# A change to a kernel

A Trainium2 kernel in Tile. Each change is traced through the code before it is run; then its result is given, and at the end why.

## The inputs

The reference program's inputs, by name, type and shape:

~~~text
L0_attn_hidden_states: float32 [8, 256, 128]
L0_attn_Wq: float32 [256, 128]
L0_attn_Wk: float32 [256, 128]
L0_attn_Wv: float32 [1024, 128]
L0_attn_Wo: float32 [128, 1024]
L0_attn_g_weight: float32 [64]
L0_ffn_gate_w: float32 [2, 128]
L0_ffn_w1: float32 [2, 128, 512]
L0_ffn_b1: float32 [2, 512]
L0_ffn_w2: float32 [2, 512, 128]
L0_ffn_b2: float32 [2, 128]
L0_ffn_sw1: float32 [128, 512]
L0_ffn_sb1: float32 [512]
L0_ffn_sw2: float32 [512, 128]
L0_ffn_sb2: float32 [128]
L1_attn_W_qkv: float32 [128, 384]
L1_attn_W_o: float32 [128, 128]
L1_ffn_Wg: float32 [8, 128]
L1_ffn_W1: float32 [8, 256, 128]
L1_ffn_W2: float32 [8, 256, 128]
L1_ffn_W3: float32 [8, 128, 256]
~~~

## The kernel

This version passes the check below. Parts that the changes do not touch are left out, as marked.

~~~python
import math
from contextlib import ExitStack
import numpy as np
import concourse.bass as bass
import concourse.tile as tile
from concourse import mybir
from concourse.masks import make_identity
from concourse._compat import with_exitstack
F32 = mybir.dt.float32
BF16 = mybir.dt.bfloat16
I32 = mybir.dt.int32
AF = mybir.ActivationFunctionType
ALU = mybir.AluOpType
AX = mybir.AxisListType
P = 128
B, T, D = 8, 256, 128
NT = B * T // P
TG = 4
NG = NT // TG
GW = TG * P
NH = 16
FD = 16
HD = 64
DH = 8
HID = 512
E, F = 8, 256
NFC = E * F // P
SN = 2 * TG + E - 1
SW = D + 2
SC = 3 * P
NEG = -1e30
LN_EPS = 1e-5
RMS_EPS = 1e-5
HEADS = [8 * f + 2 * i + j for f in range(2) for j in range(2) for i in range(4)]
# ... lines 35 to 83 left out
):
    nc = tc.nc
    early = ExitStack()
    dram = ctx.enter_context(tc.tile_pool(name="dram", bufs=1, space=bass.MemoryType.DRAM))
    cpool = ctx.enter_context(tc.tile_pool(name="const", bufs=1))
    xpool = ctx.enter_context(tc.tile_pool(name="x", bufs=6))
    gpool = ctx.enter_context(tc.tile_pool(name="group", bufs=2))
    hpool = ctx.enter_context(tc.tile_pool(name="hidden", bufs=4))
    spool = ctx.enter_context(tc.tile_pool(name="stat", bufs=4))
    first = ExitStack()
    w0pool = first.enter_context(tc.tile_pool(name="first", bufs=1, side="right"))
    layer0 = ExitStack()
    wpool = layer0.enter_context(tc.tile_pool(name="work", bufs=3))
    lpool = layer0.enter_context(tc.tile_pool(name="layer0", bufs=2))
    ps_a = early.enter_context(tc.tile_pool(name="ps_a", bufs=2, space=bass.MemoryType.PSUM))
    ps_m = early.enter_context(tc.tile_pool(name="ps_m", bufs=2, space=bass.MemoryType.PSUM))
    def m_bank(name):
        return ps_m.tile([P, 512], F32, tag="m", name=name)
    turns = [m_bank, m_bank]
    def bank(name):
        f = turns.pop(0)
        turns.append(f)
        return f(name)
    def load(src, cols, name, eng, pool=cpool):
        t = pool.tile([src.shape[0], cols], F32, tag=name, name=name, bufs=1)
        eng.dma_start(t, src)
        return t
    def load_x(g):
        t = xpool.tile([P, TG, D], F32, tag="x", name=f"x0_{g}")
        nc.sync.dma_start(
            t, x[g * GW : (g + 1) * GW, :].rearrange("(t p) d -> p t d", p=P)
        )
        return t
    def load_xt(g):
        t = lpool.tile([P, GW], F32, tag="xt", name=f"xt_{g}", bufs=NG)
        nc.sync.dma_start(t, xt[:, g * GW : (g + 1) * GW])
        return t
# ... lines 121 to 125 left out
    wo_raw = hpool.tile([P, 8 * D], F32, tag="hid", name="wo_raw")
# ... lines 127 to 137 left out
    ident = cpool.tile([P, P], F32, tag="ident", name="ident")
    make_identity(nc, ident)
    ident_bf = cpool.tile([P, P], BF16, tag="ident_bf", name="ident_bf")
    nc.vector.tensor_copy(ident_bf, ident)
    def blocks(name, inside, outside, lower):
        t = wpool.tile([P, SC], F32, tag="at", name=name)
# ... lines 144 to 155 left out
    causal = lpool.tile([P, 2 * P], F32, tag="causal", name="causal", bufs=1)
# ... lines 157 to 160 left out
    mask = cpool.tile([P, 4 * P], BF16, tag="mask", name="mask")
    for j in range(4):
        nc.vector.tensor_copy(mask[:, j * P : (j + 1) * P], neg[:, 0:P])
    before = cpool.tile([P, P], BF16, tag="before", name="before")
# ... lines 165 to 174 left out
    ones_bf = cpool.tile([P, P], BF16, tag="ones_bf", name="ones_bf")
    nc.gpsimd.memset(ones_bf, 1.0)
    slots = [
        dram.tile([SN * P, SW], F32, tag=f"slots{g}", name=f"slots{g}") for g in range(NG)
    ]
    answers = [
        dram.tile([2 * GW, D], F32, tag=f"answers{g}", name=f"answers{g}") for g in range(NG)
    ]
    empty = cpool.tile([P, SW], F32, tag="empty", name="empty")
    nc.gpsimd.memset(empty, 0.0)
    nc.gpsimd.memset(empty[:, D + 1 : D + 2], 1e6)
    for t in slots:
        nc.sync.dma_start(
            t.rearrange("(t p) w -> p t w", p=P),
            empty.unsqueeze(1).broadcast_to([P, SN, SW]),
        )
    def column(name, value):
        t = cpool.tile([P, 1], F32, tag=name, name=name)
        nc.gpsimd.memset(t, value)
        return t
# ... lines 195 to 197 left out
    wo_sb = lpool.tile([P, 8, D], F32, tag="wo", name="wo_sb", bufs=1)
# ... lines 199 to 201 left out
    ones3 = cpool.tile([3, 1], F32, tag="ones3", name="ones3")
    nc.gpsimd.memset(ones3, 1.0)
    b2col = cpool.tile([P, 1], F32, tag="b2col", name="b2col")
    gcol = cpool.tile([P, 1], F32, tag="gcol", name="gcol")
    gdiff = cpool.tile([P, P], F32, tag="gdiff", name="gdiff")
    def network_constants():
        pb = bank("pb")
        nc.tensor.matmul(pb[:, 0:1], b2_sb, ones3, start=True, stop=True)
        nc.vector.tensor_copy(b2col, pb[:, 0:1])
        nc.vector.tensor_sub(gcol, sml[:, S_GW : S_GW + 1], sml[:, S_GW + 1 : S_GW + 2])
        nc.vector.tensor_copy(gdiff, gcol.broadcast_to([P, P]))
    def transposed(src, name, eng, pbank=None, dst=None):
        pt = (pbank or bank)(f"pt_{name}")
        for t in range(TG):
            nc.tensor.transpose(pt[:, t * P : (t + 1) * P], src[:, t, :], ident)
        if dst is None:
            dst = gpool.tile([P, GW], F32, tag="xT", name=f"xT_{name}")
        if eng is nc.scalar:
            nc.scalar.copy(dst, pt)
        else:
            nc.vector.tensor_copy(dst, pt)
        return dst
    def layernorm(r, name, y=None):
        return scaled_rows(r, name, spreads(r, name), y)
    def spreads(r, name):
        n = r.shape[1]
        mv = spool.tile([P, n, 2], F32, tag="mv", name=f"mv_{name}")
        for t in range(n):
            st = spool.tile([P, 6], F32, tag="bn", name=f"bn_{name}_{t}")
            nc.vector.bn_stats(st, r[:, t, :])
            nc.vector.bn_aggr(mv[:, t, :], st)
        sd = spool.tile([P, n], F32, tag="sd", name=f"sd_{name}")
        nc.scalar.activation(sd, mv[:, :, 1], AF.Sqrt, bias=eps_ln)
        rs = spool.tile([P, n], F32, tag="rs", name=f"rs_{name}")
        nc.vector.reciprocal(rs, sd)
        return mv, rs
    def scaled_rows(r, name, spread, y=None):
        mv, rs = spread
        n = r.shape[1]
        if y is None:
            y = xpool.tile([P, n, D], F32, tag="x", name=f"x_{name}")
        for t in range(n):
            nc.vector.tensor_scalar(
                y[:, t, :],
                r[:, t, :],
                mv[:, t, 0:1],
                rs[:, t : t + 1],
                ALU.subtract,
                ALU.mult,
            )
        return y
    SQ_SCALE = 0.25 * math.sqrt(0.5)
    def attention0():
        two = cst[:, C_TWO : C_TWO + 32]
        sel = cst[:, C_SEL : C_SEL + P]
        xsum = spool.tile([P, B], F32, tag="xsum", name="xsum", bufs=1)
        vsum = spool.tile([P, 8, B], F32, tag="vsum", name="vsum", bufs=1)
        rsT = [
            lpool.tile([P, 512], F32, tag=f"rsT{i}", name=f"rsT{i}", bufs=1) for i in range(2)
# ... lines 261 to 264 left out
        def project(g):
            xT = xts[g]
            qTs[g] = lpool.tile([P, 2, GW], F32, tag="qT", name=f"qT_{g}")
            kTs[g] = gpool.tile([P, 4, GW], F32, tag="kT", name=f"kT_{g}")
            vs[g] = [
                hpool.tile([P, 2, NH * HD], F32, tag="hid", name=f"v_{g}_{s}") for s in range(2)
            ]
            def queries(f):
                pq = bank(f"pq_{g}_{f}")
                nc.tensor.matmul(
                    pq, wqk_sb[:, f * P : (f + 1) * P], xT, start=True, stop=True
                )
                nc.scalar.copy(qTs[g][:, f, :], pq)
            def keys(f):
                pk = bank(f"pk_{g}_{f}")
                nc.tensor.matmul(
                    pk, wqk_sb[:, (2 + f) * P : (3 + f) * P], xT, start=True, stop=True
                )
                for j in range(2):
                    nc.vector.tensor_scalar_mul(
                        kTs[g][:, 2 * f + j, :], pk, cst[:, C_M2 + j : C_M2 + j + 1]
                    )
            def values(t, hf):
                pv = bank(f"pv_{g}_{t}_{hf}")
                w = slice(hf * 512, (hf + 1) * 512)
                nc.tensor.matmul(
                    pv, xT[:, t * P : (t + 1) * P], wv_sb[:, w], start=True, stop=True
                )
                nc.scalar.copy(vs[g][t // 2][:, t % 2, w], pv)
# ... lines 294 to 318 left out
        def scores(n):
# ... lines 320 to 322 left out
            ps = ps_q.tile([P, 4, 512], F32, tag="q", name=f"s_{n}")
# ... lines 324 to 340 left out
            at = wpool.tile([P, 4, SC], F32, tag="at", name=f"at_{n}")
# ... lines 342 to 351 left out
        def attend0(n):
            b, s = n // 4, n % 4
            at, v = ats.pop(n), vs[b // 2][b % 2]
            py = ps_a.tile([P, 2, 2, P], F32, tag="a", name=f"py_{n}")
# ... lines 356 to 377 left out
            y = lpool.tile([P, 2, 2, P], F32, tag="y", name=f"y_{n}", bufs=11)
# ... lines 379 to 384 left out
            y2 = lpool.tile([P, 512], F32, tag="y2", name=f"y2_{n}", bufs=4)
# ... lines 386 to 388 left out
        def norms(b):
# ... lines 390 to 394 left out
            st = lpool.tile([P, 512], F32, tag="st", name=f"st_{b}", bufs=1)
            nc.vector.transpose(st, pm)
            sd = spool.tile([P, 16, 2], F32, tag="sdr", name=f"sdr_{b}")
# ... lines 398 to 406 left out
            rs = lpool.tile([P, 512], F32, tag="rs", name=f"rs_{b}", bufs=1)
            nc.vector.transpose(rs, rt)
            rs0[b] = rs
        def spread(b):
            rows = dram.tile([2, 4, 512], F32, tag="norms", name=f"nr_{b}", bufs=2)
            t = lpool.tile([P, 4, 512], F32, tag="bc", name=f"bc_{b}")
            for j in range(2):
                nc.sync.dma_start(rows[j], rs0[b][j:P:32, :])
            for j in range(2):
                nc.sync.dma_start(
                    t[j * HD : (j + 1) * HD], rows[j : j + 1].broadcast_to([HD, 4, 512])
                )
            for s in range(4):
                rs0[b, s] = t[:, s, :]
        def scaled(b, s):
            if b == B - 1:
                pb = bank(f"pbc_{b}{s}")
                r = slice(32 * s, 32 * s + 32)
                nc.tensor.matmul(pb, sel[r, :], rs0[b][r, :], start=True, stop=True)
            else:
                pb = rs0[b, s]
            yn = ys.pop(4 * b + s)
            nc.vector.tensor_mul(yn, yn, pb)
            ys[b, s] = yn.rearrange("p (c t) -> p c t", c=2)
        def outputs(b, q):
# ... lines 432 to 443 left out
            if t == 0:
                rs0["r", g] = gpool.tile([P, TG, D], F32, tag="r", name=f"r0_{g}")
# ... lines 446 to 449 left out
        def drain():
            t = [hpool.tile([P, 4, GW], F32, tag="hid", name=f"f0_{i}") for i in range(2)]
# ... lines 452 to 454 left out
            def buf(name, _):
                if name in at:
                    return at[name]
                used["hq"] += 1
                return ring[used["hq"] % 4]
            def pbank(_):
                if not ps:
                    ps.append(ps_q.tile([P, 4, 512], F32, tag="q", name="pf0"))
                used["ps"] += 1
                return ps[0][:, used["ps"] % 3, :]
# ... lines 465 to 509 left out
    def ffn0(g, buf, pbank, obank, even):
        got, hq = {}, {}
        def turn():
            got["x"] = transposed(xs[g], f"f{g}", nc.scalar)
        def split():
            pd = bank(f"pd_{g}")
            nc.tensor.matmul(pd, gdiff, got["x"], start=True, stop=True)
            got[0] = buf("x0T", g)
            nc.vector.scalar_tensor_tensor(
                got[0], pd, 0.0, got["x"], ALU.is_ge, ALU.mult
            )
            got[1] = buf("x1T", g)
            nc.gpsimd.tensor_sub(got[1], got["x"], got[0])
# ... lines 523 to 538 left out
        def down(n):
            k = (8 + n) % 12
            if n == 0:
                got["o"] = obank(f"pf_{g}")
            nc.tensor.matmul(
                got["o"],
                w2_sb[:, k * P : (k + 1) * P],
                hq.pop(n),
                start=(n == 0),
                stop=(n == 11),
            )
        def back():
            got["y"] = buf("hq", f"{g}_y")
            nc.scalar.activation(got["y"], got["o"], AF.Identity, bias=b2col)
        def ended():
            pt = pbank(f"pb_{g}")
            for t in range(TG):
                w = slice(t * P, (t + 1) * P)
                nc.tensor.transpose(pt[:, w], got["y"][:, w], ident)
            r = got["r"] = gpool.tile([P, TG, D], F32, tag="r", name=f"r1_{g}")
            nc.vector.tensor_add(r, pt.rearrange("p (t d) -> p t d", t=TG), xs[g])
            got["s"] = spreads(r, f"f{g}")
        def normed():
            xs[g] = scaled_rows(got["r"], f"f{g}", got["s"])
# ... lines 563 to 566 left out
    def in_line(lists):
        out = lists[0][:4]
        for i, pieces in enumerate(lists):
            body, ends = pieces[4:-2], pieces[-2:]
            if i + 1 < len(lists):
                after = lists[i + 1]
                body = body[:-4] + after[0:1] + body[-4:] + after[1:3]
                ends = ends[:1] + after[3:4] + ends[1:]
            out += body + ends
        return out
    def mid(name, g):
        return midpool.tile(
            [P, GW], F32, tag=name, name=f"{name}_{g}", bufs=3 if name == "hq" else 1
        )
    def o_bank(name):
        return ps_o.tile([P, 512], F32, tag="o", name=name)
    def a_bank(name):
        return ps_a.tile([P, 2, T], F32, tag="a", name=name).rearrange("p a t -> p (a t)")
    def q_bank(name):
        return ps_q.tile([P, 2, 512], F32, tag="q", name=name)[:, 0, :]
    def mid_done():
        nonlocal mpool
        mid_pools.close()
        first.close()
        mpool = ctx.enter_context(tc.tile_pool(name="layer2", bufs=2, side="right", reuse_waits="tile"))
        turns.append(o_bank)
    slot, later = [0], None
    def second_half():
        fixed, queue = {}, []
        def at(s, *piece):
            fixed.setdefault(s, []).append(piece)
# ... lines 598 to 601 left out
        maxima = [
            lpool.tile([P, 2, P], F32, tag=f"mx{i}", name=f"mx{i}", bufs=1) for i in range(2)
# ... lines 604 to 607 left out
        for i in range(2):
            t = lpool.tile([P, TG, NH, 32], F32, tag=f"vaug{i}", name=f"vaug{i}", bufs=1)
# ... lines 610 to 612 left out
        def pairs(name):
            return [
                ps_q.tile([P, 2, 512], F32, tag="q", name=f"{name}_{h}") for h in range(2)
            ]
        def inputs(g):
            rot = {}
            def turn():
                rot["x"] = transposed(xs[g], f"b{g}", nc.scalar)
                qT = lpool.tile([P, 2, GW], F32, tag="rq", name=f"rq_{g}")
                kT = gpool.tile([P, 4, GW], F32, tag="kT", name=f"kr_{g}")
                state[g] = qT, kT, vaug[g % 2]
            def rotated(n, part):
# ... lines 625 to 629 left out
                t = lpool.tile([P, 2, T], F32, tag="part", name=f"part_{g}_{n}{part}")
# ... lines 631 to 639 left out
                if part == 1:
                    full = lpool.tile([P, GW], F32, tag="rk", name=f"rk_{g}_{n}", bufs=1)
# ... lines 642 to 646 left out
                qT, kT, _ = state[g]
                if n == 0:
                    for j, rows_kept in enumerate((high, low)):
                        nc.scalar.activation(qT[:, j, :], rot[0], AF.Copy, scale=rows_kept)
                else:
                    for j in range(4):
                        nc.scalar.activation(
                            kT[:, j, :],
                            rot[1],
                            AF.Identity,
                            scale=cst[:, C_M4 + j : C_M4 + j + 1],
                            bias=cst[:, C_ONE + j : C_ONE + j + 1],
                        )
            def values():
                pv = bank(f"pw_{g}")
                for t in range(TG):
                    nc.tensor.matmul(
                        pv[:, t * P : (t + 1) * P],
                        rot["x"][:, t * P : (t + 1) * P],
                        wqkv_sb[:, 2 * P : 3 * P],
                        start=True,
                        stop=True,
                    )
                nc.scalar.copy(
                    vaug[g % 2][:, :, :, 0:DH].rearrange("p t h d -> p (t h) d"),
                    pv.rearrange("p (n d) -> p n d", d=DH),
                )
            s = 12 * g - 12
            at(s, turn)
            for n in range(2):
                at(s + 1 + 2 * n, rotated, 1 - n, 0)
                at(s + 1 + 2 * n, rotated, 1 - n, 1)
                at(s + 2 + 2 * n, masked, 1 - n)
            at(s + 6, values)
        def largest(b, part):
            qT, kT, _ = state[b // 2]
            c = (b % 2) * T
            ps = pairs(f"sa_{b}{part}")
            js = slice(0, 4) if part == 0 else slice(2 * part - 2, 2 * part)
            n_low = (3, 2, 1)[part]
            q = slice(c, c + P) if part == 0 else slice(c + P, c + T)
            k = slice(c, c + P) if part == 0 else slice(c, c + T)
            for i, r in enumerate(rows):
                o = ps[i // 2][:, i % 2, :]
                nc.tensor.matmul(
                    o.rearrange("p (j k) -> p j k", j=js.stop - js.start)[:, :n_low, :],
                    qT[r, 0, q],
                    kT[r, js.start : js.start + n_low, k],
                    start=True,
                    stop=False,
                )
            for i, r in enumerate(rows):
                if part == 1:
                    break
                o = ps[i // 2][:, i % 2, :]
                nc.tensor.matmul(
                    o.rearrange("p (j k) -> p j k", j=js.stop - js.start)[:, n_low, :],
                    qT[r, 1, q],
                    kT[r, 3, k],
                    start=False,
                    stop=False,
                )
            for i in range(4):
                o = ps[i // 2][:, i % 2, :]
                if part == 0:
                    nc.tensor.matmul(o, ident_bf, mask, start=False, stop=True)
                else:
                    nc.tensor.matmul(
                        o.rearrange("p (j k) -> p j k", j=2)[:, :, P : 2 * P],
                        ident_bf,
                        mask[:, 0 : 2 * P].rearrange("p (j k) -> p j k", j=2),
                        start=False,
                        stop=True,
                    )
            mx = maxima[b % 2][:, min(part, 1), :].rearrange("p (i r) -> p i r", r=32)
            for h in range(2):
                nc.vector.tensor_reduce(
                    mx[:, 2 * h : 2 * h + 2, 3 * js.start : 3 * js.stop - 2 : 3],
                    ps[h].rearrange("p i (j k) -> p i j k", j=js.stop - js.start),
                    AX.X,
                    ALU.max,
                    negate=True,
                )
        def turn_maxima(b):
            pt = bank(f"pmx_{b}")
            for q in range(2):
                nc.tensor.transpose(pt[:, q * P : (q + 1) * P], maxima[b % 2][:, q, :], ident)
            qT, c = state[b // 2][0], (b % 2) * T
            qms[b] = lpool.tile([P, 2, T], F32, tag="qm", name=f"qm_{b}")
            for j, rows_free in enumerate((low, high)):
                nc.vector.scalar_tensor_tensor(
                    qms[b][:, j, :],
                    pt[:, :T],
                    rows_free,
                    qT[:, j, c : c + T],
                    ALU.mult,
                    ALU.add,
                )
        def weights(b, part):
            kT = state[b // 2][1]
            c = (b % 2) * T
            ps = pairs(f"sb_{b}{part}")
            n = 2 if part < 2 else 4
            k = slice(c, c + P) if part < 2 else slice(c + P, c + T)
            q = slice(0, T) if part < 2 else slice(P, T)
            wd = T if part < 2 else P
            for jj in range(n):
                j = jj + (2 * part if part < 2 else 0)
                for i, r in enumerate(rows):
                    nc.tensor.matmul(
                        ps[i // 2][:, i % 2, jj * wd : (jj + 1) * wd],
                        kT[r, j, k],
                        qms[b][r, j // 3, q],
                        start=True,
                        stop=True,
                    )
            pr = hpool.tile([P, 4, 512], F32, tag="hid", name=f"pr_{b}{part}")
            for h in range(2):
                w = pr[:, 2 * h : 2 * h + 2, :]
                nc.scalar.activation(w, ps[h], AF.Exp)
                d = w.rearrange("p i (j q) -> p (i j) q", q=wd)[:, :, 0:P]
                last = nc.gpsimd.affine_select(
                    out=d,
                    in_=d,
                    compare_op=ALU.is_ge,
                    fill=0.0,
                    base=0,
                    pattern=[[0, 2 * n], [1, P]],
                    channel_multiplier=-1,
                )
            prs[b, part] = pr
            return last
        def attend1(b, j):
            va = state[b // 2][2]
            t, jp, jj = 2 * (b % 2), j // 2, j % 2
            if jj == 0:
                pas[b] = ps_a.tile([P, 2, T], F32, tag="a", name=f"pa_{b}{jp}")
            pa = pas[b]
            for m in range(2):
                for i, r in enumerate(rows):
                    nc.tensor.matmul(
                        pa[r, jj, :] if m == 0 else pa[r, jj, P:T],
                        va[:, t + m, 4 * i + j, :],
                        prs[b, jp][:, i, jj * T : (jj + 1) * T]
                        if m == 0
                        else prs[b, 2][:, i, j * P : (j + 1) * P],
                        start=(m == 0),
                        stop=(m == 1),
                    )
            if j == 0:
                ysb[b] = lpool.tile([P, 4, T], F32, tag="ya", name=f"ya_{b}", bufs=1)
            if jj == 1:
                nc.scalar.copy(ysb[b][:, 2 * jp : 2 * jp + 2, :], pa)
        def turned(b, q):
            pt = bank(f"pyt_{b}{q}")
            for j in range(4):
                nc.tensor.transpose(
                    pt[:, j * P : (j + 1) * P], ysb[b][:, j, q * P : (q + 1) * P], ident
                )
            heads = pt.rearrange("p (n r) -> p n r", r=32)
            den = spool.tile([P, NH, 1], F32, tag="den", name=f"den_{b}{q}")
            nc.vector.reciprocal(den, heads[:, :, DH : DH + 1])
            if q == 0:
                aug[b] = lpool.tile([P, 2, D], F32, tag="y1", name=f"y1_{b}")
            nc.vector.tensor_mul(
                aug[b][:, q, :].rearrange("p (n d) -> p n d", d=DH),
                heads[:, :, 0:DH],
                den.broadcast_to([P, NH, DH]),
            )
        def back1(b):
            y = aug.pop(b)
            pt = bank(f"pyu_{b}")
            for q in range(2):
                nc.tensor.transpose(pt[:, q * P : (q + 1) * P], y[:, q, :], ident)
            yTs[b] = lpool.tile([P, T], F32, tag="y1T", name=f"y1T_{b}")
            nc.scalar.copy(yTs[b], pt[:, :T])
        def ended1(b):
            g, s = b // 2, b % 2
            yT = yTs.pop(b)
            po = bank(f"pz_{b}")
            for q in range(2):
                nc.tensor.matmul(
                    po[:, q * P : (q + 1) * P],
                    yT[:, q * P : (q + 1) * P],
                    wo1_sb,
                    start=True,
                    stop=True,
                )
            if s == 0:
                rs[g] = gpool.tile([P, TG, D], F32, tag="r", name=f"r2_{g}")
            nc.vector.tensor_add(
                rs[g][:, 2 * s : 2 * s + 2, :],
                po[:, : 2 * P].rearrange("p (q d) -> p q d", q=2),
                xs[g][:, 2 * s : 2 * s + 2, :],
            )
            if s == 1:
                at(6 * (b + 2) + 4, normed1, g, spreads(rs[g], f"b{g}"))
        def normed1(g, spread):
            pay = [
                route.tile([P, TG, SW], F32, tag=f"pay{r}", name=f"pay{g}{r}") for r in range(2)
            ]
            xs[g] = scaled_rows(rs[g], f"b{g}", spread, pay[0][:, :, 0:D])
            nc.scalar.copy(pay[1][:, :, 0:D], xs[g])
            routed(g, pay, 12 * g + 22)
        nets, slot_is = {}, {}
        def routed(g, pay, s):
            turn, scores, chances, count, places = gates(g, xs[g], pay)
            def placed():
                slot_is[g], nets[g] = places()
            late = g == NG - 1
            for i, piece in zip((1, 2, 3, 4, 5) if late else (2, 3, 4, 5, 7), (turn, scores, count, placed, chances)):
                at(s + i, piece)
            for t in range(TG):
                at(s + (6 + t // 2 if late else 8 + t), sent, g, pay, t)
            at(s + (9 if late else 12), begun, g)
        def sent(g, pay, t):
            for r in range(2):
                i = nc.gpsimd.indirect_dma_start(
                    out=slots[g],
                    out_offset=bass.IndirectOffsetOnAxis(
                        ap=slot_is[g][:, t, r : r + 1], axis=0
                    ),
                    in_=pay[r][:, t, :],
                    in_offset=None,
                )
                apart(i, f"slots{g}")
        def begun(g):
            pieces = networks(g, nets[g])
            i = max(len(queue) - 8, 0)
            queue[i:i] = pieces[:2]
            queue.extend(pieces[2:] if i else [(None,)] * 4 + pieces[2:])
        for g in range(NG):
            inputs(g)
        for b in range(B):
            at(6 * (b + 1) + 5, turned, b, 0)
            at(6 * (b + 1) + 5, turned, b, 1)
            at(6 * (b + 2) + 2, back1, b)
            at(6 * (b + 2) + 3, ended1, b)
        queue += in_line(
            [ffn0(g, mid, bank, o_bank, lambda _: slot[0] % 2 == 0) for g in range(1, NG)]
        )
        s = -14
        while s < 6 * B or fixed or queue:
            slot[0] = s
            b, k = s // 6, s % 6
            if s == FREE:
                mid_done()
            if s == LATE:
                turns.extend([a_bank, q_bank, q_bank])
            if 0 <= b < B:
                if k == 0:
                    turn_maxima(b)
            if k % 2 == 0 and 0 <= b + 1 < B:
                largest(b + 1, k // 2)
            if k % 2 == 1 and 0 <= b < B:
                weights(b, k // 2)
            for f, *a in fixed.pop(s, ()):
                f(*a)
            n, left = 0, len(queue)
            if s < FREE and left:
                ends = [i for i, f in enumerate(queue) if f[0].__name__ == "normed"]
                n = -(-(ends[0] + 1) // (12 * (NG - len(ends)) - 13 - s))
            elif s < LATE:
                n = 2 - s % 2
            elif s < LAST:
                n = -(-left // (LAST - s))
            else:
                n = 6
            for _ in range(min(n, len(queue))):
                f, *a = queue.pop(0)
                if f is not None:
                    f(*a)
            if 1 <= k <= 4 and 0 <= b - 1 < B:
                attend1(b - 1, k - 1)
            s += 1
    def gates(g, x3, pay):
        got = {}
        def turn():
            dst = route.tile([P, GW], F32, tag="gT", name=f"gT_{g}", bufs=1)
            got["xT"] = transposed(x3, f"g{g}", nc.scalar, dst=dst)
        def scores():
            pg = bank(f"pe_{g}")
            for t in range(TG):
                nc.tensor.matmul(
                    pg[:, E * t : E * (t + 1)],
                    got["xT"][:, t * P : (t + 1) * P],
                    sml[:, S_WG : S_WG + E],
                    start=True,
                    stop=True,
                )
            got["ranks"] = ranks(g, pg)
        def count():
            got["counts"] = counts(g, got["ranks"][2])
        return (
            turn,
            scores,
            lambda: chances(g, *got["ranks"], pay),
            count,
            lambda: places(g, got["counts"], got["ranks"][3]),
        )
    def ranks(g, pg):
        s = spool.tile([P, TG, E], F32, tag="gs", name=f"gs_{g}")
        nc.vector.tensor_copy(s.rearrange("p t e -> p (t e)"), pg[:, : E * TG])
        shape = [P, TG, E, E]
        other = s.unsqueeze(2).broadcast_to(shape)
        own = s.unsqueeze(3).broadcast_to(shape)
        gt = spool.tile(shape, F32, tag="gt", name=f"gt_{g}", bufs=1)
        nc.vector.tensor_tensor(gt, other, own, ALU.is_gt)
        ge = spool.tile(shape, F32, tag="ge", name=f"ge_{g}", bufs=1)
        nc.vector.tensor_tensor(ge, other, own, ALU.is_ge)
        ge_f = ge.rearrange("p t a b -> p t (a b)")
        nc.vector.tensor_mul(
            ge_f,
            ge_f,
            cst[:, C_TRI : C_TRI + E * E].unsqueeze(1).broadcast_to([P, TG, E * E]),
        )
        nc.vector.tensor_max(gt, gt, ge)
        rank = spool.tile([P, TG, E], F32, tag="rank", name=f"rank_{g}")
        nc.vector.tensor_reduce(rank, gt, AX.X, ALU.add)
        chosen = route.tile([P, TG + 1, E], BF16, tag="chosen", name=f"chosen_{g}")
        nc.gpsimd.memset(chosen[:, TG, :], 0.0)
        nc.vector.tensor_single_scalar(chosen[:, 0:TG, :], rank, 2.0, op=ALU.is_lt)
        ranked = route.tile([P, TG, 2, E], F32, tag="ranked", name=f"ranked_{g}")
        for n in range(2):
            nc.vector.tensor_single_scalar(ranked[:, :, n, :], rank, float(n), op=ALU.is_equal)
        return s, rank, chosen, ranked
    def chances(g, s, rank, chosen, ranked, pay):
        top = spool.tile([P, TG, 1], F32, tag="top", name=f"top_{g}")
        nc.vector.tensor_reduce(top, s, AX.X, ALU.max)
        nc.vector.tensor_sub(s, s, top.broadcast_to([P, TG, E]))
        ex = spool.tile([P, TG, E], F32, tag="ex", name=f"ex_{g}")
        nc.scalar.activation(ex, s, AF.Exp)
        num = spool.tile([P, TG, E], F32, tag="num", name=f"num_{g}")
        nc.vector.scalar_tensor_tensor(num, rank, 2.0, ex, ALU.is_lt, ALU.mult)
        den = spool.tile([P, TG, 1], F32, tag="gden", name=f"gden_{g}")
        nc.vector.tensor_reduce(den, num, AX.X, ALU.add)
        rec = spool.tile([P, TG, 1], F32, tag="grec", name=f"grec_{g}")
        nc.vector.reciprocal(rec, den)
        gt = spool.tile([P, TG, E], F32, tag="gate", name=f"gate_{g}")
        nc.vector.tensor_mul(gt, num, rec.broadcast_to([P, TG, E]))
        w = spool.tile([P, TG, 2, E], F32, tag="gw", name=f"gw_{g}")
        nc.vector.tensor_mul(w, ranked, gt.unsqueeze(2).broadcast_to([P, TG, 2, E]))
        for n in range(2):
            nc.vector.tensor_reduce(pay[n][:, :, D : D + 1], w[:, :, n, :], AX.X, ALU.add)
            nc.vector.tensor_copy(
                pay[n][:, :, D + 1], cst[:, C_DEST + n : C_DEST + 2 * TG : 2]
            )
    def counts(g, chosen):
        n = TG
        pc = bank(f"pc1_{g}")
        pcv = pc[:, : E * (n + 1)].rearrange("p (t e) -> p t e", e=E)
        nc.tensor.matmul(
            pc[:, : E * (n + 1)],
            before,
            chosen.rearrange("p t e -> p (t e)"),
            start=True,
            stop=False,
        )
        for t in range(n):
            nc.tensor.matmul(
                pcv[:, t + 1 :, :],
                ones_bf,
                chosen[:, t : t + 1, :].broadcast_to([P, n - t, E]),
                start=False,
                stop=(t == n - 1),
            )
        return pcv
    def places(g, pcv, ranked):
        n = TG
        cnt = spool.tile([P, n + 1, E], F32, tag="cnt", name=f"cnt_{g}", bufs=1)
        nc.vector.tensor_copy(cnt, pcv)
        q = spool.tile([P, E, n], F32, tag="cq", name=f"cq_{g}", bufs=1)
        nc.vector.tensor_tensor(
            q,
            cnt[:, n, :].unsqueeze(2).broadcast_to([P, E, n]),
            cst[:, C_FULL : C_FULL + n].unsqueeze(1).broadcast_to([P, E, n]),
            ALU.is_gt,
        )
        tiles = spool.tile([P, E], F32, tag="tiles", name=f"tiles_{g}", bufs=1)
        nc.vector.tensor_reduce(tiles, q, AX.X, ALU.add)
        w = spool.tile([P, E, E], F32, tag="cw", name=f"cw_{g}", bufs=1)
        nc.vector.tensor_tensor(
            w,
            tiles.unsqueeze(1).broadcast_to([P, E, E]),
            cst[:, C_TRI : C_TRI + E * E].rearrange("p (a b) -> p a b", a=E),
            ALU.mult,
        )
        base = spool.tile([P, E], F32, tag="base", name=f"base_{g}", bufs=1)
        nc.vector.tensor_reduce(base, w, AX.X, ALU.add)
        place = spool.tile([P, n, E], F32, tag="place", name=f"place_{g}", bufs=1)
        nc.vector.scalar_tensor_tensor(
            place,
            base.unsqueeze(1).broadcast_to([P, n, E]),
            float(P),
            cnt[:, 0:n, :],
            ALU.mult,
            ALU.add,
        )
        pick2 = spool.tile([P, n, 2, E], F32, tag="pick2", name=f"pick2_{g}", bufs=1)
        nc.vector.tensor_tensor(
            pick2, ranked, place.unsqueeze(2).broadcast_to([P, n, 2, E]), ALU.mult
        )
        slot = spool.tile([P, n, 2], F32, tag="slot", name=f"slot_{g}", bufs=1)
        nc.vector.tensor_reduce(slot, pick2, AX.X, ALU.add)
        slot_i = spool.tile([P, n, 2], I32, tag="slot_i", name=f"slot_i_{g}", bufs=2)
        nc.vector.tensor_copy(slot_i, slot)
        nc.vector.tensor_add(base, base, tiles)
        u = spool.tile([P, SN, E], F32, tag="cu", name=f"cu_{g}", bufs=1)
        nc.vector.tensor_tensor(
            u,
            base.unsqueeze(1).broadcast_to([P, SN, E]),
            cst[:, C_TILE : C_TILE + SN].unsqueeze(2).broadcast_to([P, SN, E]),
            ALU.is_le,
        )
        nets = spool.tile([P, SN], F32, tag="nets", name=f"nets_{g}", bufs=1)
        nc.vector.tensor_reduce(nets, u, AX.X, ALU.add)
        nets_i = spool.tile([P, SN], I32, tag="nets_i", name=f"nets_i_{g}", bufs=3)
        nc.vector.tensor_scalar_min(nets_i, nets, float(E - 1))
        return slot_i, nets_i
    def apart(i, group):
        tc.declare_no_dep(i.ins, group=group, reason="each row is written once")
        tc.add_to_no_dep_group(group, i.ins)
    def networks(g, nets_i):
        xg, xT, h, hT, di, gs, net = {}, {}, {}, {}, {}, {}, {}
        n_chunks = -(-SN // TG)
        n_pairs = -(-SN // 2)
        def fetch(c):
            k = min(TG, SN - c * TG)
            xg[c] = mpool.tile([P, TG, SW], F32, tag="xg", name=f"xg_{g}{c}", bufs=3)
            nc.sync.dma_start(
                xg[c][:, :k, :],
                slots[g][c * GW : c * GW + k * P, :].rearrange("(t p) w -> p t w", p=P),
            )
        def turn_in(c):
            k = min(TG, SN - c * TG)
            pt = bank(f"px_{g}{c}")
            for t in range(k):
                nc.tensor.transpose(pt[:, t * P : (t + 1) * P], xg[c][:, t, 0:D], ident)
            xT[c] = mpool.tile([P, GW], F32, tag="xTs", name=f"xTs_{g}{c}")
            if slot[0] % 2 == 0 and slot[0] < LATE:
                nc.scalar.copy(xT[c][:, : k * P], pt[:, : k * P])
            else:
                nc.vector.tensor_copy(xT[c][:, : k * P], pt[:, : k * P])
            gs[c] = spool.tile([P, TG], F32, tag="gs4", name=f"gs4_{g}{c}")
            nc.gpsimd.tensor_copy(gs[c][:, :k], xg[c][:, :k, D])
            di[c] = spool.tile([P, TG], I32, tag="di", name=f"di_{g}{c}")
            nc.gpsimd.tensor_copy(di[c][:, :k], xg[c][:, :k, D + 1])
            if c + 2 < n_chunks:
                fetch(c + 2)
        def up(i):
            net[i] = nc.values_load(
                nets_i[0:1, i : i + 1],
                engines=[mybir.EngineType.PE],
                min_val=0,
                max_val=E - 1,
                skip_runtime_bounds_check_because="a count of at most 8, and no more than 7",
            )
            ph = bank(f"pg_{g}{i}")
            nc.tensor.matmul(
                ph,
                xT[i // TG][:, (i % TG) * P : (i % TG + 1) * P],
                e12_sb[:, bass.ds(net[i], 1), :].rearrange("p e f -> p (e f)"),
                start=True,
                stop=True,
            )
            h[i] = mpool.tile([P, F], F32, tag="hg", name=f"hg_{g}{i}", bufs=4)
            sl = mpool.tile([P, F], F32, tag="sl", name=f"sg_{g}{i}")
            if slot[0] < LATE:
                nc.scalar.activation(sl, ph[:, 0:F], AF.Tanh, scale=0.5)
                nc.vector.scalar_tensor_tensor(sl, sl, 1.0, ph[:, 0:F], ALU.add, ALU.mult)
                nc.vector.scalar_tensor_tensor(
                    h[i], sl, 0.5, ph[:, F : 2 * F], ALU.mult, ALU.mult
                )
            else:
                nc.scalar.activation(sl, ph[:, 0:F], AF.Silu)
                nc.vector.tensor_mul(h[i], ph[:, F : 2 * F], sl)
        def turn(m):
            k = min(2, SN - 2 * m)
            pt = bank(f"pt_{g}{m}")
            for a in range(k):
                for c in range(2):
                    w = slice((2 * a + c) * P, (2 * a + c + 1) * P)
                    nc.tensor.transpose(pt[:, w], h[2 * m + a][:, c * P : (c + 1) * P], ident)
            hT[m] = mpool.tile([P, 4, P], F32, tag="hT", name=f"hT_{g}{m}")
            nc.scalar.copy(
                hT[m][:, : 2 * k].rearrange("p a q -> p (a q)"), pt[:, : 2 * k * P]
            )
        def down(m):
            k = min(2, SN - 2 * m)
            po = bank(f"pd1_{g}{m}")
            yg = mpool.tile([P, 2, D], F32, tag="yg", name=f"yg_{g}{m}", bufs=3)
            for a in range(k):
                i = 2 * m + a
                for c in range(2):
                    nc.tensor.matmul(
                        po[:, a * P : (a + 1) * P],
                        hT[m][:, 2 * a + c, :],
                        e3_sb[:, bass.ds(net[i], 1), c * D : (c + 1) * D].rearrange(
                            "p e d -> p (e d)"
                        ),
                        start=(c == 0),
                        stop=(c == 1),
                    )
            for a in range(k):
                i = 2 * m + a
                c, t = i // TG, i % TG
                gt = gs[c][:, t : t + 1]
                if a == 0 and slot[0] >= LATE:
                    nc.vector.tensor_scalar_mul(yg[:, a, :], po[:, a * P : (a + 1) * P], gt)
                else:
                    nc.scalar.activation(
                        yg[:, a, :], po[:, a * P : (a + 1) * P], AF.Copy, scale=gt
                    )
                j = nc.gpsimd.indirect_dma_start(
                    out=answers[g],
                    out_offset=bass.IndirectOffsetOnAxis(ap=di[c][:, t : t + 1], axis=0),
                    in_=yg[:, a, :],
                    in_offset=None,
                    bounds_check=2 * GW - 1,
                    oob_is_err=False,
                )
                apart(j, f"answers{g}")
            if m == n_pairs - 1:
                joined(g)
        out = [(fetch, 0), (fetch, 1), (turn_in, 0)]
        for m in range(n_pairs + 2):
            for i in (2 * m, 2 * m + 1):
                if i < SN:
                    out.append((up, i))
                if i == 2 * m and m % 2 == 0 and m // 2 + 1 < n_chunks:
                    out.append((turn_in, m // 2 + 1))
            if 0 <= m - 1 < n_pairs:
                out.append((turn, m - 1))
            if m - 2 >= 0:
                out.append((down, m - 2))
        return out
    def joined(g):
        got = {}
        def fetched():
            y = got["y"] = mpool.tile([P, TG, 2, D], F32, tag="yb", name=f"yb_{g}")
            a = answers[g].rearrange("(t p r) d -> p t r d", t=TG, r=2)
            if g < NG - 1:
                nc.sync.dma_start(y, a)
            else:
                for t in range(TG):
                    nc.sync.dma_start(y[:, t], a[:, t])
        def added(ts):
            r, y = got["y"][:, ts, 0, :], got["y"][:, ts, 1, :]
            nc.vector.tensor_add(r, r, y)
            nc.vector.tensor_add(r, r, xs[g][:, ts, :])
        def spread(ts):
            got["s", ts.start] = spreads(got["y"][:, ts, 0, :], f"o{g}{ts.start}")
        def stored(ts):
            y = scaled_rows(
                got["y"][:, ts, 0, :], f"o{g}", got["s", ts.start], got["y"][:, ts, 1, :]
            )
            nc.sync.dma_start(
                out[g * GW + ts.start * P : g * GW + ts.stop * P, :].rearrange(
                    "(t p) d -> p t d", p=P
                ),
                y,
            )
        s = slot[0] + 3 - slot[0] % 2
        later(s, fetched)
        if g < NG - 1:
            for i, f in enumerate((added, spread, stored)):
                later(s + (2 + 2 * i if s < LATE else 1 + i), f, slice(0, TG))
        else:
            for h in range(2):
                for f in (added, spread, stored):
                    later(s + 1, f, slice(2 * h, 2 * h + 2))
    with (
        layer0,
        tc.tile_pool(name="ps_q", bufs=1, space=bass.MemoryType.PSUM) as ps_q,
        tc.manual_schedule(engines={mybir.EngineType.PE}),
    ):
        attention0()
    early.close()
    mid_pools = ExitStack()
    route = ctx.enter_context(tc.tile_pool(name="route", bufs=3, reuse_waits="tile"))
    e12_sb = load(e12, 2 * E * F, "e12", nc.sync, route).rearrange("p (e f) -> p e f", e=E)
    e3_sb = load(e3, E * F, "e3", nc.sync, route).rearrange("p (e d) -> p e d", e=E)
    lpool = ctx.enter_context(tc.tile_pool(name="layer1", bufs=2, reuse_waits="tile"))
    midpool = mid_pools.enter_context(tc.tile_pool(name="mid", bufs=1, side="right", reuse_waits="tile"))
    ps_q = ctx.enter_context(tc.tile_pool(name="ps_q", bufs=2, space=bass.MemoryType.PSUM, reuse_waits="tile"))
    ps_a = ctx.enter_context(tc.tile_pool(name="ps_a", bufs=1, space=bass.MemoryType.PSUM, reuse_waits="tile"))
    ps_m = ctx.enter_context(tc.tile_pool(name="ps_m", bufs=2, space=bass.MemoryType.PSUM, reuse_waits="tile"))
    ps_o = ctx.enter_context(tc.tile_pool(name="ps_o", bufs=1, space=bass.MemoryType.PSUM, reuse_waits="tile"))
    mpool = None
    FREE, LATE, LAST = 24, 6 * (B + 1), 6 * (B + 1) + 14
    with tc.manual_schedule(engines={mybir.EngineType.PE}):
        second_half()
_ORDER = [
    "x",
    "xt",
    "wqk",
    "wv",
    "wo",
    "small",
    "b2",
    "w1",
    "w2",
    "wqkv",
    "wsw",
    "wo1",
    "e12",
    "e3",
    "consts",
]
def laid_out(i):
    def chunks(w, n):
        return w.reshape(n, P, -1).transpose(1, 0, 2).reshape(P, -1)
    order = np.array(
        [128 * n + 32 * a + 8 * ((j - 1) % 4) + d for n in range(2) for a in range(4) for j in range(4) for d in range(DH)]
    )
    w1 = np.concatenate([i["L0_ffn_w1"], i["L0_ffn_sw1"][None]])
    w2 = np.concatenate([i["L0_ffn_w2"], i["L0_ffn_sw2"][None]])
    b1 = np.concatenate([i["L0_ffn_b1"], i["L0_ffn_sb1"][None]])
    qkv = i["L1_attn_W_qkv"]
    return {
        "x": i["L0_attn_hidden_states"].reshape(B * T, D),
        "wqk": np.concatenate([i["L0_attn_Wq"].T, i["L0_attn_Wk"].T], 1),
        "xt": i["L0_attn_hidden_states"].reshape(B * T, D).T,
        "wv": i["L0_attn_Wv"].reshape(NH, HD, D)[HEADS].reshape(NH * HD, D).T,
        "wo": chunks(i["L0_attn_Wo"].T.reshape(NH, HD, D)[HEADS].reshape(NH * HD, D), 8),
        "small": np.concatenate(
            [
                i["L0_ffn_gate_w"].T,
                i["L1_ffn_Wg"].T,
                b1.reshape(12, P).T,
                np.tile(i["L0_attn_g_weight"], 2)[:, None],
            ],
            1,
        ),
        "b2": np.concatenate([i["L0_ffn_b2"], i["L0_ffn_sb2"][None]]),
        "w1": w1.transpose(1, 0, 2).reshape(P, -1),
        "w2": chunks(w2.reshape(12 * P, D), 12),
        "wqkv": np.concatenate([qkv[:, order], qkv[:, 2 * D :]], 1),
        "wsw": qkv[:, order].reshape(D, 2 * NH, 2, DH // 2)[:, :, ::-1].reshape(D, 2 * D),
        "wo1": i["L1_attn_W_o"].reshape(4, 4, DH, D).transpose(1, 0, 2, 3).reshape(D, D),
        "e12": np.concatenate([i["L1_ffn_W1"], i["L1_ffn_W2"]], 1).reshape(2 * E * F, D).T,
        "e3": chunks(i["L1_ffn_W3"].transpose(0, 2, 1).reshape(E * F, D), NFC),
        "consts": shape_constants(),
    }
def kernel(**inputs):
    import concourse.bacc as bacc
    from concourse.bass_utils import run_bass_kernel_spmd
    given = laid_out({k: np.asarray(v) for k, v in inputs.items()})
    nc = bacc.Bacc("TRN2", target_bir_lowering=False, num_devices=1)
    arrays, args = {}, []
    for name in _ORDER:
        a = np.ascontiguousarray(given[name])
        arrays[f"in_{name}"] = a
        args.append(
            nc.dram_tensor(
                f"in_{name}", a.shape, mybir.dt.from_np(a.dtype), kind="ExternalInput"
            ).ap()
        )
    args.append(nc.dram_tensor("out_0", (B * T, D), F32, kind="ExternalOutput").ap())
    with tile.TileContext(nc) as tc:
        network(tc, *args)
    r = run_bass_kernel_spmd(nc, [arrays], core_ids=[0])
    return r.results[0]["out_0"].reshape(B, T, D)
~~~

## The check

Each version is built for the chip and then run in the instruction-level simulator with its race detector on. The run must end, and the outputs must be finite and agree with the reference within bounds. A version can fail by a data race, a semaphore race, a deadlock, NaN or inf, wrong values, a read of memory that it has not written, or a refusal by the build. The simulator fills memory that was never written with NaN and refuses most reads of bytes that still belong to an earlier tile. Tile gives a tile its slot at its first write; tiles of one tag take their slots in the order in which the code first writes them, while other ready work may be reordered; a deadlock over slots is found when the kernel is built. The race detector takes semaphore waits and drains, with what follows from them, as order. Queue order serves between TensorE's matmuls and transposes, except in the row-tile case below; on another engine it does not order a compute instruction's write after an earlier compute instruction's read, whatever the distance. It also counts as data races, when nothing orders them, two engines on one PSUM bank and 32-partition quadrant, reads included; two matmuls from different row tiles of one tiling mode into one bank and quadrant; and two Pool instructions in which different Q7 cores both read or both write the same 16 partitions, the cores being counted from each operand's start partition. A wait on an engine's compute instruction covers its earlier compute instructions. Most reads of SBUF or PSUM bytes last written under another tensor's name are refused, padding included.

## Change 1, to the kernel above

~~~diff
--- before.py
+++ after.py
@@ -843,7 +843,7 @@
                 at(6 * (b + 2) + 4, normed1, g, spreads(rs[g], f"b{g}"))
         def normed1(g, spread):
             pay = [
-                route.tile([P, TG, SW], F32, tag=f"pay{r}", name=f"pay{g}{r}") for r in range(2)
+                route.tile([P, TG, SW], F32, tag=f"pay{r}", name=f"pay{g}{r}", bufs=4) for r in range(2)
             ]
             xs[g] = scaled_rows(rs[g], f"b{g}", spread, pay[0][:, :, 0:D])
             nc.scalar.copy(pay[1][:, :, 0:D], xs[g])
@@ -1010,11 +1010,11 @@
                 start=False,
                 stop=(t == n - 1),
             )
-        return pcv
-    def places(g, pcv, ranked):
-        n = TG
         cnt = spool.tile([P, n + 1, E], F32, tag="cnt", name=f"cnt_{g}", bufs=1)
         nc.vector.tensor_copy(cnt, pcv)
+        return cnt
+    def places(g, cnt, ranked):
+        n = TG
         q = spool.tile([P, E, n], F32, tag="cq", name=f"cq_{g}", bufs=1)
         nc.vector.tensor_tensor(
             q,
@@ -1234,7 +1234,9 @@
     ps_o = ctx.enter_context(tc.tile_pool(name="ps_o", bufs=1, space=bass.MemoryType.PSUM, reuse_waits="tile"))
     mpool = None
     FREE, LATE, LAST = 24, 6 * (B + 1), 6 * (B + 1) + 14
-    with tc.manual_schedule(engines={mybir.EngineType.PE}):
+    with tc.manual_schedule(
+        engines={mybir.EngineType.PE, mybir.EngineType.Activation, mybir.EngineType.DVE, mybir.EngineType.SP}
+    ):
         second_half()
 _ORDER = [
     "x",
~~~

### Trace

1. Hunks.
- `pay{r}` gets `bufs=4`, pool default 3: two SBUF tags in `route`, [128,4,130] F32, 2080 B per partition per slot.
- The `cnt` tile ([128,5,8] F32, `bufs=1`) and its copy out of PSUM move from `places` to `counts`, which now returns `cnt`.
- `manual_schedule` in the second half names PE, Activation, DVE and SP. Pool stays free.

2. Do the names connect? `got["counts"] = counts(g, got["ranks"][2])` stores `cnt`, and `places(g, got["counts"], got["ranks"][3])` reads it as `cnt[:, n, :]` and `cnt[:, 0:n, :]`, with `n = TG` still set in both. The matmul from `before` writes all 40 columns with `start=True`, and the `ones_bf` matmuls add to columns 8 onward. The copy takes exactly those 40. VectorE may read PSUM and write fp32 SBUF. One `cnt` slot holds from slot s+4 to s+5 (late: s+3 to s+4), and the next group's count is about 12 slots later.

3. What can fixed order break? An engine can stall for ever if a tile's first write stands before the last access of the tile whose slot it needs. The `pc1` bank was such a case: it lived from `count` to `placed` while `bank()` kept turning. Its reader now directly follows the matmuls.

4. `pay`: `normed1(g)` runs at 12g+22, thus 22, 34, 46, 58. `xs[g]` is `pay[0]`, read again in `added`. Queue for g=0: begun at 34, 4 empties plus 37 pieces = 41. Slots 34 to 45 pop 18, leaving 23; `begun(1)` makes 60. Slots 46 to 53 pop 12, leaving 48, of which 13 reach the end of g=0. From 54 four per slot: the last `down` is at 57, `fetched` at 59, `added` at 60. With three slots, the write at 58 would wait on a DVE read at 60. Four slots serve all four groups, so nothing is reused.

5. `nets_i`, 3 slots: group 3 is placed at 62; group 0's `up(14)` is popped before 57. `slot_i`, 2 slots: group 1's sends end at 45, before 62. `chosen` and `ranked`, 3 slots, end at `count` and at `chances` in their own group.

6. `hid`, 4 slots: `weights(b+1,1)` at k=3 needs `pr_b0`, last read by `attend1(b,1)` at k=2. `weights(b+1,2)` at k=5 needs `pr_b1`, last read at k=4. The following part 0 needs `pr_b2`, also ended at k=4. `kT`: kr_{g+2} is written at 12g+14, after the last `weights` at 12g+11. `ya`, 1 slot: written from k=2, read at k=5.

7. Network tiles: `hg` has 4 slots and `up(4)` follows `turn(0)`. `xTs` has 2, and `turn_in(2)` stands after `up(4)`, past `up(3)`. `xg` has 3: `fetch(3)` comes in `turn_in(1)`, after chunk 0's readers. `hT` has 2: `turn(m-1)` follows `down(m-3)`. `yb` has 2: `stored(0)` is at 62, long before group 2 joins.

8. PSUM: `pa` lives from j=0 to the copy at j=1, and `a_bank` enters at 54, after the last attend at 52. `q_bank` enters after `weights(7,2)` at 47. `o_bank` enters at 24, past the last `normed` at 23. Other banks are evacuated inside their piece.

9. SP order: `fetched` may stall SP on scattered answers, but its producers (`down`, earlier in the code) need only earlier fetches. Pool remains free, and its instructions need only earlier producers. `r`, 2 slots: r1_2 ends by 11, r2_0 lives 15 to 22, r1_3 ends by 23, r2_1 starts at 27. `mv` holds few of four.

10. Space: growth is 2 × 2080 = 4160 B. Visible late pools are about x 12 KiB, group 24, hidden 32, layer1 44, route 43.3, layer2 31.1, sum near 186 KiB. Stat adds about 10 and const about 10 more. The Trainium skill's SBUF page gives about 208 KiB usable. Some constants are left out, so the exact total cannot be formed; it looks tight, without a shown overflow.

11. The lines of `ffn0`, `rotated` and `inputs` are partly left out; their printed parts follow production order, and nothing is guessed beyond that. No new cross-engine access lacks a tile dependency. The riskiest spot is the pay write at 58 against the read at 60, closed by `bufs=4`; next is the count bank, closed by the moved copy. Space is the remaining doubt. The forecast is a pass.

Verdict before the run: it passes the check (chance of passing: 77 in 100).

### Result

The version passed the check. It also gave the right result on a Trainium2 chip.

## Why change 1 passed

A near version deadlocked:

~~~text
DeadlockException: Deadlock detected!
Tile pz_4_3510 (needed by I-3511, InstMatmult from kernel.py::828) is waiting for a slot of tag 'o' of pool 'ps_o' (bufs=1); all of that tag's slots are held by pc1_1_3457.
If the tiles on a line above must be live at the same time, raise bufs= for their tag or give some of them another tag.
  line 1308, in kernel: with tile.TileContext(nc) as tc:
~~~

From that version to this one:

~~~diff
--- before.py
+++ after.py
@@ -844,5 +844,5 @@
         def normed1(g, spread):
             pay = [
-                route.tile([P, TG, SW], F32, tag=f"pay{r}", name=f"pay{g}{r}") for r in range(2)
+                route.tile([P, TG, SW], F32, tag=f"pay{r}", name=f"pay{g}{r}", bufs=4) for r in range(2)
             ]
             xs[g] = scaled_rows(rs[g], f"b{g}", spread, pay[0][:, :, 0:D])
@@ -1011,9 +1011,9 @@
                 stop=(t == n - 1),
             )
-        return pcv
-    def places(g, pcv, ranked):
-        n = TG
         cnt = spool.tile([P, n + 1, E], F32, tag="cnt", name=f"cnt_{g}", bufs=1)
         nc.vector.tensor_copy(cnt, pcv)
+        return cnt
+    def places(g, cnt, ranked):
+        n = TG
         q = spool.tile([P, E, n], F32, tag="cq", name=f"cq_{g}", bufs=1)
         nc.vector.tensor_tensor(
@@ -1236,5 +1236,5 @@
     FREE, LATE, LAST = 24, 6 * (B + 1), 6 * (B + 1) + 14
     with tc.manual_schedule(
-        engines={mybir.EngineType.PE, mybir.EngineType.Activation, mybir.EngineType.DVE, mybir.EngineType.Pool, mybir.EngineType.SP}
+        engines={mybir.EngineType.PE, mybir.EngineType.Activation, mybir.EngineType.DVE, mybir.EngineType.SP}
     ):
         second_half()
~~~

The easiest break was the count's PSUM bank. PE and DVE now follow code order, and from slot 24 `turns` holds three banks: two of `ps_m` and the single one of `ps_o`.

For g=1, `count` runs at 34+4=38. The queue then pops `turn_in(0)` and `up(0)`, each taking a bank, so the third request after `pc1_1` is `pz_4` in `ended1(4)` at 39. That is the `ps_o` bank again.

In the near version the copy out of `pc1_1` stood in `places`, run by `placed`, also at 39. `ended1(4)` was registered before the loop and `placed` only at 34, so `ended1(4)` comes first. Its DVE add needs `pz_4`, `pz_4` needs the slot of `pc1_1`, and the copy that frees it stands behind that add. The message names exactly this tile, tag and holder; the DVE half of the cycle is read from the code.

Now `nc.vector.tensor_copy(cnt, pcv)` stands in `counts`, ahead of any later bank request.

A second likely cycle is closed by `bufs=4` on `pay`. With three slots, `normed1(3)` at 58 would need the slot of `xs[0]`, which `added` reads on DVE at 60. No message shows that one (not run alone).

The deciding rule, that a fixed-order engine must not need a slot freed by its own later instruction, follows from the code and the message.

The trace in hindsight. The forecast was right. Step 3 decided it by naming the `pc1` bank held from `count` to `placed`, though it did not run the turns to the clash with `pz_4`. Step 4 closed the `pay` slots with a correct count: 41, 23, 60, 48, last `down` at 57, read at 60.

Step 8 is false in "past the last `normed` at 23": for the last group the divisor is 12*3-13-s = 23-s, which is 1 at s=22, so everything up to `normed` is popped by slot 22.

"Other banks are evacuated inside their piece" in step 8 rested partly on left-out lines of `rotated` and `ffn0`, and it is false for `pf_{g}`: `down(0)` takes that bank of `ps_o` and `back`, a later piece, reads it. This does no harm, since `o_bank` joins `turns` only at 24. Step 10's total was partial. The result settles that the space fits and that no slot cycle remains.

To carry over. When DVE joins PE in a manual schedule, run the bank rotation and each tag's slots by hand, and check that no tile's first write stands in code order before the last access of the tile whose slot it takes.
